# A change to a kernel

A Trainium2 kernel in raw Bass. Each change is traced through the code before it is run; then its result is given, and at the end why.

## The kernel

This version passes the check below. Parts that the changes do not touch are left out, as marked.

~~~python
import concourse.bass as bass
from concourse import mybir
from concourse.alu_op_type import AluOpType as ALU
from contextlib import ExitStack, contextmanager
import math
import numpy as np
F32 = mybir.dt.float32
F32R = mybir.dt.float32r
BF16 = mybir.dt.bfloat16
I32 = mybir.dt.int32
ACT = mybir.ActivationFunctionType
AX = mybir.AxisListType
P = 128
S, D, H = 1024, 512, 32
R, L, HALF = 128, 32, 32
NOPE, VD = 64, 128
I = 1376
G, HG = 8, 4
KR = 2 * HALF + L
KD = D // P
NS = S // P
QB = 512
NQB = S // QB
NC, IT = I // P, I % P
EPS_RMS, EPS_LN = 1e-6, 1e-5
FLOOR = 0.25
MASKED = -1e30
STEPS = [(qb, kt) for qb in range(NQB) for kt in range((qb + 1) * QB // P)]
# ... lines 29 to 31 left out
def softmax_scale():
    m = 0.1 * math.log(128.0) + 1.0
    return (NOPE + 2 * HALF) ** -0.5 * m * m
def width(qb, kt):
    return min(QB, (qb + 1) * QB - kt * P)
class Count:
    def __init__(self, handle):
        self.h, self.n = handle, 0
    def inc(self, ins, k=1):
        ins.then_inc(self.h, k)
        self.n += k
        return self.n
def build(nc, t, out):
    pe, act, dve, pool, sp = nc.tensor, nc.scalar, nc.vector, nc.gpsimd, nc.sync
    top = ExitStack()
    with top:
        def sem(name):
            return Count(top.enter_context(nc.semaphore(name)))
        def sb(name, shape, dt=F32, where=top, side=None):
            if side:
                return where.enter_context(nc.sbuf_tensor(name, shape, dt, side=side))
            return where.enter_context(nc.sbuf_tensor(name, shape, dt))
        s_seen = [sem("s_seen_pool"), sem("s_seen_sp"), sem("s_seen_dve")]
        def wait(eng, s, value, alone=False):
            eng.wait_ge(s.h, value)
            if not isinstance(value, int) and (alone or eng in (sp, pool)):
                eng.sem_inc(s_seen[(pool, sp, dve).index(eng)].h, 1)
        PS = top.enter_context(nc.psum_tensor("PS", [P, 8, 512], F32))
        ident = sb("ident", [P, P])
        ones = sb("ones", [P, P])
# ... lines 62 to 80 stand in the diff
        s_const.inc(pool.memset(eps[:, 1:2], EPS_LN))
        wait(pool, s_const, 4)
        s_const.inc(pool.affine_select(out=ident[:], in_=ident[:], compare_op=ALU.not_equal, fill=1.0,
                                       base=0, pattern=[[-1, P]], channel_multiplier=1))
        with ExitStack() as shared:
            KH = sb("KH", [P, S], F32R, shared)
            KL = sb("KL", [P, S], F32R, shared)
            V = sb("V", [P, NS, L], F32, shared)
            QNH = sb("QNH", [P, S], F32R, shared)
# ... lines 90 to 108 stand in the diff
        DI = sb("DI", [P, 2, D], I32)
# ... lines 110 to 328 stand in the diff
    WF = sb("WF", [P, 3 * P], F32, c)
    WH = sb("WH", [P, 3 * P], F32R, c)
# ... lines 331 to 341 stand in the diff
    s_wf = sem("s_wf")
    s_wh = sem("s_wh")
    s_wl = sem("s_wl")
    s_af = sem("s_af")
    s_ar = sem("s_ar")
    s_re = sem("s_re")
    s_th = sem("s_th")
    s_lh = sem("s_lh")
    s_tl = sem("s_tl")
    s_q = [sem(f"s_q{h}") for h in range(HG)]
    s_nm = sem("s_nm")
    s_nd = sem("s_nd")
    s_st = sem("s_st")
    s_p = sem("s_p")
    s_pv = sem("s_pv")
    s_o = sem("s_o")
    s_rd = sem("s_rd")
    s_no = sem("s_no")
    s_mk = sem("s_mk")
# ... lines 361 to 366 stand in the diff
    UM = HG * (NS + NS // 2) + 1
# ... lines 368 to 385 stand in the diff
    pool.sem_inc(s_wl.h, 1)
    pool.sem_inc(s_re.h, 1)
    pool.sem_inc(s_tl.h, 1)
    sp.sem_inc(s_nd.h, 16)
    for h in range(HG):
        sp.sem_inc(s_q[h].h, 48)
    act.sem_inc(s_p.h, 2)
    pe.sem_inc(s_pv.h, 3)
    pe.sem_inc(s_st.h, NPAIR)
    def load_weights(grp):
        s_w.inc(sp.dma_start(WP[:], t["wq_pe"][bass.ds(grp, 1)].rearrange("g p n -> (g p) n")), 16)
        s_w.inc(sp.dma_start(WN[:].rearrange("p h r -> p (h r)"),
                             t["wq_nope"][bass.ds(grp, 1)].rearrange("g p n -> (g p) n")), 16)
        s_w.inc(sp.dma_start(WK[:].rearrange("p h r -> p (h r)"),
                             t["wk"][bass.ds(grp, 1)].rearrange("g p n -> (g p) n")), 16)
    def send_queries(grp, par):
# ... lines 402 to 404 left out
        for h in range(HG):
            for b in range(3):
                s_q[h].inc(sp.dma_start(Q[b * 32:(b + 1) * 32, par, :, h, :].bitcast(F32),
                                        TQ[h * 32:(h + 1) * 32, b, :, :].bitcast(F32)), 16)
# ... lines 409 to 416 left out
    def queries(side, grp):
        def weights():
            n, bank = side.take()
            unit_of["weights"] = side.at
            wait(pe, s_w, 48 * (grp + 1))
            for h in range(HG):
                ins = pe.matmul(bank[:, h * L:(h + 1) * L], WN[:, h, :], WK[:, h, :], start=True, stop=True)
            s_af.inc(ins)
# ... lines 425 to 434 left out
        def project(block, hf):
            cols = slice(hf * 512, hf * 512 + 512)
            n, bank = side.take()
            wait(pe, s_wl, 1 + grp + 1)
            for k, (w, q) in enumerate(((WH, QNH), (WL, QNH), (WH, QNL))):
                ins = pe.matmul(bank, w[:, block * P:(block + 1) * P], q[:, cols], start=(k == 0), stop=(k == 2))
            s_af.inc(ins)
            return n, bank
        def even(hf):
            cols = slice(hf * 512, hf * 512 + 512)
            n, bank = project(0, hf)
# ... lines 446 to 449 left out
        def odd(hf):
            cols = slice(hf * 512, hf * 512 + 512)
            half = 2 * grp + hf
            n, bank = project(1, hf)
# ... lines 454 to 457 left out
            wait(pool, s_tl, half + 1)
            s_re.inc(pool.tensor_tensor(RE[:, 0, :], RT[:, 0, :], RT[:, 1, :], ALU.subtract))
            s_re.inc(pool.tensor_tensor(RE[:, 1, :], RT[:, 2, :], RT[:, 3, :], ALU.add))
        def latent(hf):
            cols = slice(hf * 512, hf * 512 + 512)
            n, bank = project(2, hf)
# ... lines 464 to 471 left out
        def split(hf):
            cols = slice(hf * 512, hf * 512 + 512)
            half = 2 * grp + hf
# ... lines 475 to 477 left out
            wait(act, s_re, 1 + 2 * half + 2)
            s_th.inc(act.activation(TQ[:, 0:2, 0, cols], RE[:], ACT.Copy))
            wait(pool, s_th, half + 1)
# ... lines 481 to 484 left out
    def maxima(side, grp, par):
        def part_of(h, qt, part):
            n, bank = side.take()
            wait(pe, s_q[h], 48 * (grp + 2))
            lo = part * 512
            w = min(512, (qt + 1) * P - lo)
            diagonal = (qt + 1) * P == lo + w
            ins = pe.matmul(bank[:, 0:w], Q[0:KR, par, 0, h, qt * P:(qt + 1) * P], KH[0:KR, lo:lo + w],
                            start=True, stop=not diagonal)
            if diagonal:
                ins = pe.matmul(bank[:, w - P:w], identb[:], maskb[:], start=False, stop=True)
            s_af.inc(ins)
            wait(dve, s_af, n + 1)
            dst = NMb[:, h, qt - NS // 2:qt - NS // 2 + 1] if part else NMa[:, h, qt:qt + 1]
            s_ar.inc(dve.tensor_reduce(dst, bank[:, 0:w], axis=AX.X, op=ALU.max, negate=True))
        def combine():
            wait(dve, s_ar, 2 + side.first + side.at)
            s_nm.inc(dve.tensor_tensor(NMa[:, :, NS // 2:], NMa[:, :, NS // 2:], NMb[:], ALU.min))
        def rows():
            n, bank = side.take()
# ... lines 505 to 515 left out
        work = []
# ... lines 517 to 522 left out
    def load_late():
        for h in range(HG):
            wait(sp, s_q[h], 48 * (G + 1))
        s_xr = g("s_xr")
# ... lines 527 to 530 left out
    def fold_values(side):
        MH, ML = g("MH"), g("ML")
        def fold(m):
            n, bank = side.take()
            wait(pe, s_wv, 16)
            wait(pe, s_wo[m % 2], 16 * (m // 2 + 1))
            for h in range(HG):
                ins = pe.matmul(bank[h * L:(h + 1) * L, :], WV[:, m, h, :], WO[m % 2][:, h, :], start=True, stop=True)
            s_af.inc(ins)
            if m + 2 < G:
                wait(sp, s_af, n + 1)
                load_wo(m + 2)
            wait(dve, s_af, n + 1)
            if m == 0:
                wait(dve, s_st, NPAIR * G)
            s_mh.inc(dve.tensor_copy(MH[:, m, :], bank))
            wait(dve, s_mh, m + 1)
            s_ar.inc(dve.tensor_tensor(ML[:, m, :], bank, MH[:, m, :].bitcast(F32), ALU.subtract))
        return [(0.06 + 0.1 * m, lambda m=m: fold(m), 1.3) for m in range(G)]
    def scores(grp, par, s, h):
        qb, kt = STEPS[s]
# ... lines 552 to 560 left out
        ks = slice(kt * P, (kt + 1) * P)
        dst = PS[:, h, 0:w]
        pe.matmul(dst, KH[:, ks], Q[:, par, 0, h, q0:q0 + w], start=True, stop=False)
        pe.matmul(dst, KL[:, ks], Q[:, par, 0, h, q0:q0 + w], start=False, stop=False)
        ins = pe.matmul(dst, KH[:, ks], Q[:, par, 1, h, q0:q0 + w], start=False, stop=not diagonal)
        if diagonal:
            ins = pe.matmul(PS[:, h, 0:P], maskb[:], identb[:], start=False, stop=True)
        if h % 2:
            s_st.inc(ins)
            wait(act, s_st, NPAIR + pair + 1)
            wait(act, s_pv, NSTEP * grp + s + 1)
            s_p.inc(act.activation(PR[:, s % 3, 2 * p:2 * p + 2, 0:w], PS[:, 2 * p:2 * p + 2, 0:w], ACT.Exp))
    def values(grp, s, bank):
        qb, kt = STEPS[s]
        w = width(qb, kt)
        if bank == 4:
            wait(pe, s_p, 2 + NPAIR * grp + 2 * s + 2)
            if kt == 0:
                wait(pe, s_o, 2 + 2 * (2 * grp + qb))
        for h in range(HG):
            ins = pe.matmul(PS[h * L:(h + 1) * L, bank, QB - w:QB], V[:, kt, :] if bank == 4 else ones[:, 0:L],
                            PR[:, s % 3, h, 0:w], start=(kt == 0), stop=(kt == (qb + 1) * QB // P - 1))
        if bank == 5:
            s_pv.inc(ins)
    def empty(grp, qb):
        wait(act, s_pv, 3 + NSTEP * grp + (4 if qb == 0 else NSTEP))
        wait(act, s_no, 1 + 2 * grp + qb)
        s_o.inc(act.activation(RD[:], PS[:, 5, :], ACT.Copy))
        s_o.inc(act.activation(out_of(grp, qb), PS[:, 4, :], ACT.Copy))
    def out_of(grp, qb):
        return attn[:, bass.ds(grp, 1), qb * QB:(qb + 1) * QB].rearrange("p g q -> p (g q)")
    def invert(grp, qb, n):
        wait(dve, s_o, 2 + 2 * (2 * grp + qb) + 1)
        ap = RD[:, n * P:(n + 1) * P]
        s_rd.inc(dve.reciprocal(ap, ap))
    def normalise(grp, qb):
# ... lines 597 to 609 stand in the diff
            load_weights(grp + 2)
        if with_maxima:
            send_queries(grp + 1, 1 - par)
            work += maxima(side, grp + 1, 1 - par)
        if with_queries:
            work += queries(side, grp + 2)
        elif with_maxima:
            load_late()
        total = sum(width(*STEPS[s]) for s in range(NSTEP))
        place = free = 0.0
        def advance(cost, everything=False):
            nonlocal place, free
            place += cost / total
            work.sort(key=lambda x: x[0])
            while work and (everything or max(work[0][0], free - SLACK) <= place):
                _, f, busy = work.pop(0)
                f()
                free = max(free, place) + busy / WINDOW_US
        for s in range(NSTEP + 1):
            if s < NSTEP:
                for h in range(HG):
                    scores(grp, par, s, h)
                    advance(3 * width(*STEPS[s]) / 16)
            if s > 0:
                if s == NSTEP:
                    advance(0, everything=True)
                for bank in (4, 5):
                    values(grp, s - 1, bank)
                    advance(width(*STEPS[s - 1]) / 8)
            if s == 4:
                empty(grp, 0)
                work += [(place + 0.03 * n, lambda n=n: invert(grp, 0, n), 0.9) for n in range(4)]
                work.append((place + 0.1, lambda: normalise(grp, 0), 0.0))
                if last:
                    work.append((place + 0.101, lambda: tiles_ready(0), 0.0))
        empty(grp, 1)
        for n in range(4):
            invert(grp, 1, n)
        normalise(grp, 1)
        if last:
            tiles_ready(1)
    load_weights(0)
    first = Side(0, 0)
    for _, f, _ in queries(first, 0):
        f()
    send_queries(0, 0)
# ... lines 656 to 664 stand in the diff
    window(G - 2, 0, True, False)
    window(G - 1, 1, False, False)
    wait(sp, s_nd, 16 * (G + 1))
    return dict(values=(s_pv, 3 + NSTEP * G), blocks=(s_no, 1 + 2 * G), folded=(s_ar, 2 + UQ + UNITS * G - UQ + G))
def phase_project(nc, t, c, sb, sem, wait, sh):
    pe, act, dve, pool, sp = nc.tensor, nc.scalar, nc.vector, nc.gpsimd, nc.sync
    g = lambda k: sh[k]
    PS, attn, gate_a, x1, h2H, h2L, MH, ML = map(g, ("PS", "attn", "gate_a", "x1", "h2H", "h2L", "MH", "ML"))
    stats, mv, rstd, eps, mod_col, ident, done = map(g, ("stats", "mv", "rstd", "eps", "mod_col", "ident", "done"))
    AH = sb("AH", [P, 2, G, P], F32R, c)
    AL = sb("AL", [P, 2, G, P], F32R, c)
    Y = sb("Y", [P, 2, D], F32, c)
    xn = sb("xn", [P, 2, D], F32, c)
    full = sb("full", [P, 2, KD, P], F32, c)
# ... lines 679 to 683 left out
    s_mv = sem("s_mv")
    s_sq = sem("s_sq")
    s_rs = sem("s_rs")
    s_xn = sem("s_xn")
    s_tr = sem("s_tr")
    s_full = sem("s_full")
    s_hi = sem("s_hi")
    s_lo = sem("s_lo")
    def load_chunk(ch, b, m_=P):
        for w, name in ((0, "gate_w"), (1, "up_w")):
            s_fw[b].inc(sp.dma_start(g("WI")[:, b, w, :, 0:m_], t[name][:, :, bass.ds(ch * P, m_)]), 16)
        s_fw[b].inc(sp.dma_start(g("DI")[0:m_, b, :], t["down_w"][bass.ds(ch * P, m_), :]), 16)
    s_fw = [sem("s_fw0"), sem("s_fw1")]
    for key in ("values", "blocks"):
        wait(sp, *done[key])
# ... lines 699 to 702 left out
    wait(pool, g("s_xr"), 16)
    for e, s in ((pe, s_y), (pe, s_tr), (dve, s_yr), (pool, s_yg), (act, s_full), (pool, s_lo)):
        e.sem_inc(s.h, 2)
    def convert(st, b):
        src = attn[:, :, bass.ds(st * P, P)]
        wait(act, g("s_tiles"), st + 1)
# ... lines 709 to 712 left out
    def products(st, b):
        wait(pe, s_al, st + 1)
        wait(pe, s_yr, st + 1)
        for n, (a, w) in enumerate(((AH, MH), (AL, MH), (AH, ML))):
            for grp in range(G):
                ins = pe.matmul(PS[:, b, :], a[:, b, grp, :], w[:, grp, :],
# ... lines 719 to 726 left out
    def tile_of(st):
        return x1[:, bass.ds(st, 1), :].rearrange("p n d -> p (n d)")
    def normalise(st, b):
        wait(dve, s_yg, 2 + st + 1)
        s_mv.inc(dve.bn_stats(stats[:, b, :], tile_of(st)))
        wait(dve, s_mv, 2 * st + 1, alone=True)
        s_mv.inc(dve.bn_aggr(mv[:, b, :], stats[:, b, :]))
        wait(act, s_mv, 2 * st + 2)
        s_sq.inc(act.activation(rstd[:, b:b + 1], mv[:, b, 1:2], ACT.Sqrt, bias=eps[:, 1:2]))
        wait(dve, s_sq, st + 1)
        s_rs.inc(dve.reciprocal(rstd[:, b:b + 1], rstd[:, b:b + 1]))
        wait(dve, s_rs, st + 1)
        wait(dve, s_tr, st + 1)
        s_xn.inc(dve.tensor_scalar(xn[:, b, :], tile_of(st), mv[:, b, 0:1], rstd[:, b:b + 1], ALU.subtract, ALU.mult))
    def modulate(st, b):
        wait(pe, s_xn, st + 1)
        wait(pe, s_full, st + 1)
        for d in range(KD):
            ins = pe.transpose(PS[:, 2 + b, d * P:(d + 1) * P], xn[:, b, d * P:(d + 1) * P], ident[:])
        s_tr.inc(ins)
        wait(act, s_tr, 2 + st + 1)
        wait(act, s_lo, st + 1)
        for d in range(KD):
            ins = act.activation(full[:, b, d, :], PS[:, 2 + b, d * P:(d + 1) * P], ACT.Identity,
                                 scale=mod_col[:, 2, d:d + 1], bias=mod_col[:, 3, d:d + 1])
        s_full.inc(ins)
        cols = bass.ds(st * P, P)
        wait(dve, s_full, 2 + st + 1)
        s_hi.inc(dve.tensor_copy(h2H[:, :, cols], full[:, b]))
        wait(pool, s_hi, st + 1)
        s_lo.inc(pool.tensor_tensor(h2L[:, :, cols], full[:, b], h2H[:, :, cols].bitcast(F32), ALU.subtract))
    def step(st, b, first=False, last=False):
        if not last:
            convert(st + 1, 1 - b)
        products(st, b)
        residual(st, b)
        if not first:
            modulate(st - 1, 1 - b)
        normalise(st, b)
    convert(0, 0)
    step(0, 0, first=True)
# ... lines 768 to 772 left out
    return dict(products=(s_y, 2 + NS), lo=s_lo, load_chunk=load_chunk, s_fw=s_fw)
def phase_ffn(nc, t, sb, sem, wait, sh, out):
    pe, act, dve, pool, sp = nc.tensor, nc.scalar, nc.vector, nc.gpsimd, nc.sync
    g = lambda k: sh[k]
    PS, gate_b, x1, h2H, h2L, ffn_s, WI, DI, Q, last = map(g, (
# ... lines 778 to 794 left out
    dve.sem_inc(s_hid.h, 2)
    pe.sem_inc(s_u.h, 2)
    def prepare(ch, turn, b, m_=P):
        wait(act, s_fw[b], 48 * (turn + 1))
# ... lines 799 to 809 left out
    def gate_up(ch, b, m_=P):
        wait(pe, s_l, ch + 1)
        wait(pe, s_hid, ch + 1)
        for w, s in ((0, s_g), (1, s_u)):
            for hf in range(2):
                if isinstance(ch, int) and ch == 0 and w == 0:
                    wait(pe, last["lo"], 2 + NS // 2 * (hf + 1))
# ... lines 817 to 824 left out
        s_sg.inc(act.activation(SG[0:m_, :].rearrange("p (b n) -> p b n", b=2), PS[0:m_, 4 * b:4 * b + 2, :], ACT.Silu,
                                scale=ffn_s[0:m_, 0:1]))
# ... lines 827 to 836 left out
    wait(act, *last["products"])
    wait(act, last["lo"], 2 + NS)
# ... lines 839 to 856 left out
    def part(hl, b):
        whole = Q[:, b, hl].rearrange("p h s -> p (h s)")
        lo = whole.shape[1] // 2 if b == 0 else 0
        return whole[:, lo:lo + NCH * P].rearrange("p (c n) -> p c n", n=P)
    HH, HL = [part(0, b) for b in range(2)], [part(1, b) for b in range(2)]
# ... lines 862 to 869 left out
    for e, s in ((pe, s_y), (dve, s_yr), (pool, s_ot)):
        e.sem_inc(s.h, 2)
    for s in s_st:
        sp.sem_inc(s.h, 16)
    def convert(st, b, rest):
        if not rest:
            wait(act, s_y, st + 1)
            src, dst, dst_lo = hid[:, :, bass.ds(st * P, P)], HH[b][:, 0:NC, :], HL[b][:, 0:NC, :]
        else:
            src, dst, dst_lo = hid_last[0:IT, bass.ds(st * P, P)], HH[b][0:IT, NC, :], HL[b][0:IT, NC, :]
# ... lines 880 to 882 left out
    def down(st, b):
        wait(pe, s_yr, st + 1)
        for rest, chunks in ((0, range(NC)), (1, (NC,))):
            wait(pe, s_hl, 2 * st + 1 + rest)
            k = IT if rest else P
            for n, (a, w) in enumerate(((HH, DH), (HL, DH), (HH, DL))):
                for ch in chunks:
                    ins = pe.matmul(PS[:, b, :], a[b][0:k, ch, :], w[0:k, ch, :],
# ... lines 891 to 895 left out
        s_yr.inc(dve.scalar_tensor_tensor(out=Y[:, b], in0=PS[:, b, :], scalar=ffn_s[:, 2:3], in1=gate_b[:],
                                          op0=ALU.mult, op1=ALU.mult))
# ... lines 898 to 902 left out
    wait(act, s_u, 2 + NC)
    wait(act, s_hid, 2 + NC)
# ... lines 905 to 911 left out
    with nc.Fori(0, NS // 2 - 1) as i:
# ... lines 913 to 917 left out
    for rest in range(2):
        convert(NS - 1, 1, rest)
    for b in range(2):
        down(NS - 2 + b, b)
        finish(NS - 2 + b, NS // 2 - 1, b)
    for b in range(2):
        wait(sp, s_st[b], 16 * (NS // 2 + 1))
    nc.all_engine_barrier()
def rotary_tables():
    dim, base, factor, orig = 2 * HALF, 10000.0, 128.0, 1024
# ... lines 928 to 931 left out
    ramp = np.clip((np.arange(dim // 2, dtype=np.float32) - low) / (hi - low), 0.0, 1.0)
    keep = 1.0 - ramp
    extra = 1.0 / base ** (np.arange(0, dim, 2, dtype=np.float32) / dim)
    inv = extra / factor * (1.0 - keep) + extra * keep
    freqs = np.outer(np.arange(S, dtype=np.float32), inv)
    return np.cos(freqs).astype(np.float32), np.sin(freqs).astype(np.float32)
def kernel(**inputs):
    import concourse.bacc as bacc
    from concourse.bass_utils import run_bass_kernel_spmd
    a = {k: np.asarray(v) for k, v in inputs.items()}
    cosT, sinT = (m.T for m in rotary_tables())
    wq = a["L0_attn_wq_b"].reshape(G, HG, NOPE + 2 * HALF, R)
    pe_rows = wq[:, :, NOPE:, :].reshape(G, HG, HALF, 2, R)
    wkv = a["L0_attn_wkv_b"].reshape(G, HG, NOPE + VD, L)
    ckv, kpe = a["L0_attn_wkv_a"][:L], a["L0_attn_wkv_a"][L:]
    wa = np.concatenate([a["L0_attn_wq_a"], kpe[0::2], kpe[1::2], ckv, kpe[1::2], kpe[0::2]], 0)
    chunks = lambda w: w.T.reshape(KD, P, -1).transpose(1, 0, 2)
    t = {
        "x": a["L0_attn_x"][0],
        "c": a["L0_c"].reshape(KD, P).T,
# ... lines 952 to 962 stand in the diff
        "wv": wkv[:, :, NOPE:, :].transpose(2, 0, 1, 3).reshape(VD, G * HG * L),
        "wo": a["L0_attn_wo"].reshape(D, G, HG, VD).transpose(1, 3, 2, 0).reshape(G, VD, HG * D),
        "gate_w": chunks(a["L0_ffn_gate_w"]),
        "up_w": chunks(a["L0_ffn_up_w"]),
        "down_w": a["L0_ffn_down_w"].T,
    }
    nc = bacc.Bacc("TRN2", target_bir_lowering=False, num_devices=1)
    arrays, aps = {}, {}
    for name, v in t.items():
        v = np.ascontiguousarray(v)
        arrays["in_" + name] = v
        aps[name] = nc.dram_tensor("in_" + name, v.shape, mybir.dt.from_np(v.dtype), kind="ExternalInput").ap()
    out = nc.dram_tensor("out_0", (S, D), F32, kind="ExternalOutput").ap()
    build(nc, aps, out)
    r = run_bass_kernel_spmd(nc, [arrays], core_ids=[0])
    return r.results[0]["out_0"].reshape(1, S, D)
~~~

## The check

Each version is built for the chip and then run in the instruction-level simulator with its race detector on. The run must end, and the outputs must be finite and agree with the reference within bounds. A version can fail by a data race, a semaphore race, a deadlock, NaN or inf, wrong values, a read of memory that it has not written, or a refusal by the build. The simulator fills memory that was never written with NaN and refuses most reads of bytes that still belong to an earlier tile. The race detector takes semaphore waits and drains, with what follows from them, as order. Queue order serves between TensorE's matmuls and transposes, except in the row-tile case below; on another engine it does not order a compute instruction's write after an earlier compute instruction's read, whatever the distance. It also counts as data races, when nothing orders them, two engines on one PSUM bank and 32-partition quadrant, reads included; two matmuls from different row tiles of one tiling mode into one bank and quadrant; and two Pool instructions in which different Q7 cores both read or both write the same 16 partitions, the cores being counted from each operand's start partition. A wait on an engine's compute instruction covers its earlier compute instructions. Most reads of SBUF or PSUM bytes last written under another tensor's name are refused, padding included.

## Change 1, to the kernel above

~~~diff
--- before.py
+++ after.py
@@ -62,19 +62,27 @@
         gate_a = sb("gate_a", [P, D])
         gate_b = sb("gate_b", [P, D])
         lnq = sb("lnq", [P, 1])
-        lnkv = sb("lnkv", [P, 1])
+        cT = sb("cT", [P, KD])
+        silu_c = sb("silu_c", [P, KD])
         ffn_s = sb("ffn_s", [P, 3])
         mod_col = sb("mod_col", [P, 4, KD])
         eps = sb("eps", [P, 2])
         stats = sb("stats", [P, NS, 6])
         mv = sb("mv", [P, NS, 2])
         rstd = sb("rstd", [P, NS])
-        wide = sb("wide", [P, NC, S])
-        attn = wide[:, 0:G, :]
-        s_const, s_small, s_x = sem("s_const"), sem("s_small"), sem("s_x")
-        s_out = sem("s_out")
-        def barrier():
-            nc.all_engine_barrier()
+        Q = sb("Q", [P, 2, 2, HG, S], F32R, top, "right")
+        TQ = sb("TQ", [P, 3, 2, S], F32R, top, "right")
+        x1 = TQ[:, 0:2].bitcast(F32).rearrange("p b l (n d) -> p (b l n) d", d=D)
+        wo_slot = TQ[:, 2].bitcast(F32)
+        MH = Q[:, 0, 0].rearrange("p h (n d) -> p (h n) d", d=D)
+        ML = Q[:, 0, 1].rearrange("p h (n d) -> p (h n) d", d=D)
+        h2H, h2L = Q[:, 1, 0], Q[:, 1, 1]
+        s_const, s_small = sem("s_const"), sem("s_small")
+        s_k1 = sem("s_k1")
+        s_scb = sem("s_scb")
+        s_ql = sem("s_ql")
+        s_xr = sem("s_xr")
+        s_tiles = sem("s_tiles")
         s_const.inc(pool.memset(ident[:], 0.0))
         s_const.inc(pool.memset(ones[:], 1.0))
         s_const.inc(pool.memset(eps[:, 0:1], EPS_RMS))
@@ -90,19 +98,14 @@
             QNL = sb("QNL", [P, S], F32R, shared)
             cos = sb("cos", [P, S], F32, shared)
             sin = sb("sin", [P, S], F32, shared)
+            PR = sb("PR", [P, 3, HG, QB], F32, shared)
+            RD = sb("RD", [P, QB], F32, shared)
+            scb = RD[:].rearrange("p (k n) -> p k n", k=KD)
+            load_mod, mod_columns, mod_rows, s_wm, s_m, s_mc = modulations(nc, t, None, sb, sem, wait, locals())
             with ExitStack() as c:
                 phase_inputs(nc, t, c, sb, sem, wait, locals())
-            barrier()
-            Q = sb("Q", [P, 2, 2, HG, S], F32R, top, "right")
-            TQ = sb("TQ", [P, 3, 2, S], F32R, top, "right")
-            flat = lambda ap: ap.rearrange("p a b -> p (a b)")
-            wo_slot = TQ[:, 2].bitcast(F32)
-            x1 = TQ[:, 0:2].bitcast(F32).rearrange("p b l (n d) -> p (b l n) d", d=D)
-            MH = Q[:, 0, 0].rearrange("p h (n d) -> p (h n) d", d=D)
-            ML = Q[:, 0, 1].rearrange("p h (n d) -> p (h n) d", d=D)
-            h2H, h2L = Q[:, 1, 0], Q[:, 1, 1]
-            s_xr = sem("s_xr")
-            s_tiles = sem("s_tiles")
+            wide = sb("wide", [P, NC, S], F32, top, "right")
+            attn = wide[:, 0:G, :]
             with ExitStack() as c:
                 done = phase_attention(nc, t, c, sb, sem, wait, locals())
         WI = sb("WI", [P, 2, 2, KD, P], I32)
@@ -110,219 +113,218 @@
         with ExitStack() as c:
             last = phase_project(nc, t, c, sb, sem, wait, locals())
         phase_ffn(nc, t, sb, sem, wait, locals(), out)
-def normalise_transpose(nc, c, sb, sem, wait, tag, x, ready, mod, outH, outL, sh):
-    pe, act, dve, pool = nc.tensor, nc.scalar, nc.vector, nc.gpsimd
-    PS, ident, mv, stats, rstd, mod_col, eps = (sh[k] for k in ("PS", "ident", "mv", "stats", "rstd", "mod_col", "eps"))
-    xn = sb("xn" + tag, [P, NS, D], F32, c)
-    full = sb("hfull" + tag, [P, 2, 512], F32, c)
-    s_mv, s_sq, s_rs, s_xn, s_tr, s_full, s_hi, s_lo = (sem(n + tag) for n in (
-        "s_mv", "s_sq", "s_rs", "s_xn", "s_tr", "s_full", "s_hi", "s_lo"))
-    for st in range(NS):
-        ready(dve, st)
-        s_mv.inc(dve.bn_stats(stats[:, st, :], x[:, st, :]))
-        wait(dve, s_mv, s_mv.n)
-        s_mv.inc(dve.bn_aggr(mv[:, st, :], stats[:, st, :]))
-        if st % 4 == 3:
-            half = slice(st - 3, st + 1)
-            wait(act, s_mv, s_mv.n)
-            s_sq.inc(act.activation(rstd[:, half], mv[:, half, 1], ACT.Sqrt, bias=eps[:, 1:2]))
-            wait(dve, s_sq, s_sq.n)
-            s_rs.inc(dve.reciprocal(rstd[:, half], rstd[:, half]))
-            wait(dve, s_rs, s_rs.n)
-            for k in range(st - 3, st + 1):
-                s_xn.inc(dve.tensor_scalar(xn[:, k, :], x[:, k, :], mv[:, k, 0:1], rstd[:, k:k + 1],
-                                           ALU.subtract, ALU.mult))
-    for n in range(2 * KD):
-        hf, d = divmod(n, KD)
-        wait(pe, s_xn, 4 * (hf + 1))
-        for k in range(4):
-            ins = pe.transpose(PS[:, n, k * P:(k + 1) * P], xn[:, 4 * hf + k, d * P:(d + 1) * P], ident[:])
-        s_tr.inc(ins)
-        cols = slice(hf * 512, hf * 512 + 512)
-        wait(act, s_tr, s_tr.n)
-        mod(act)
-        if n >= 2:
-            wait(act, s_lo, n - 1)
-        s_full.inc(act.activation(full[:, n % 2, :], PS[:, n, :], ACT.Identity,
-                                  scale=mod_col[:, sh["which"], d:d + 1], bias=mod_col[:, sh["which"] + 1, d:d + 1]))
-        wait(dve, s_full, n + 1)
-        s_hi.inc(dve.tensor_copy(outH[:, d, cols], full[:, n % 2, :]))
-        wait(pool, s_hi, n + 1)
-        s_lo.inc(pool.tensor_tensor(outL[:, d, cols], full[:, n % 2, :], outH[:, d, cols].bitcast(F32), ALU.subtract))
-    return s_hi, s_lo, s_tr, s_full
 def phase_inputs(nc, t, c, sb, sem, wait, sh):
     pe, act, dve, pool, sp = nc.tensor, nc.scalar, nc.vector, nc.gpsimd, nc.sync
     g = lambda k: sh[k]
     PS, ident, ones, KH, KL, V, QNH, QNL, cos, sin = map(g, ("PS", "ident", "ones", "KH", "KL", "V", "QNH", "QNL", "cos", "sin"))
-    gate_a, gate_b, lnq, lnkv, ffn_s, mod_col, eps = map(g, (
-        "gate_a", "gate_b", "lnq", "lnkv", "ffn_s", "mod_col", "eps"))
-    s_const, s_small = g("s_const"), g("s_small")
-    x = sb("x_in", [P, NS, D], F32, c)
-    cT = sb("cT", [P, 3, KD], F32, c)
-    wm = sb("wm", [P, 2, KD, D], F32, c)
-    WA = sb("WA", [P, KD, R + KR + 2 * HALF], F32, c)
-    WAH = sb("WAH", [P, KD, R + KR + 2 * HALF], F32R, c)
-    WAL = sb("WAL", [P, KD, R + KR + 2 * HALF], F32R, c)
-    hH = sb("hH", [P, KD, S], F32R, c)
-    hL = sb("hL", [P, KD, S], F32R, c)
-    tmp = sb("tmp", [P, 3, 512], F32, c)
-    swap_sin = sb("swap_sin", [2 * HALF, S], F32, c)
-    KF = sb("KF", [P, S], F32, c)
-    scb = sb("scb", [P, KD, P], F32, c)
-    s_xt = [sem(f"s_xt{i}") for i in range(NS)]
-    s_wm = [sem(f"s_wm{i}") for i in range(6)]
+    lnq, ffn_s, mod_col, eps, Q, PR, x, scb = map(g, ("lnq", "ffn_s", "mod_col", "eps", "Q", "PR", "x1", "scb"))
+    stats, mv, rstd, s_const, s_small = map(g, ("stats", "mv", "rstd", "s_const", "s_small"))
+    ROWS = R + KR + 2 * HALF
+    KV = R + 2 * HALF
+    cT, silu_c = g("cT"), g("silu_c")
+    WA = sb("WA", [P, KD, ROWS], F32, c, "right")
+    WAH = sb("WAH", [P, KD, ROWS], F32R, c, "right")
+    WAL = sb("WAL", [P, KD, ROWS], F32R, c, "right")
+    xn = sb("xn1", [P, 2, D], F32, c, "right")
+    full = sb("full1", [P, 2, KD, P], F32, c, "right")
+    hH = sb("hH", [P, 2, KD, P], F32R, c, "right")
+    hL = sb("hL", [P, 2, KD, P], F32R, c, "right")
+    rope_k = sb("rope_k", [P, NS, 2, 2 * HALF], F32, c, "right")
+    lnkv = sb("lnkv", [P, L], F32, c, "right")
+    squares = sb("squares", [P, 2, R + L], F32, c, "right")
+    ms = sb("ms", [P, 2, 2], F32, c, "right")
+    rms = sb("rms", [P, 2, 2], F32, c, "right")
+    qn = sb("qn", [P, 2, R], F32, c, "right")
+    rot = sb("rot", [P, 2, 2, 2 * HALF], F32, c, "right")
+    key = sb("key", [P, 2, KR], F32, c, "right")
+    s_xh = [sem("s_xh0"), sem("s_xh1")]
+    s_wm = g("s_wm")
     s_wa, s_rope = sem("s_wa"), sem("s_rope")
-    s_small.inc(sp.dma_start(cT[:, 0, :], t["c"]), 16)
+    s_small.inc(sp.dma_start(cT[:], t["c"]), 16)
     xt = t["x"].rearrange("(n p) d -> p n d", p=P)
-    for st in range(NS):
-        s_xt[st].inc(act.dma_start(x[:, st, :], xt[:, st, :]), 16)
-    for b, k in enumerate((1, 0)):
-        s_wm[b].inc(sp.dma_start(wm[:, b, :, :], t["wmod"][k]), 16)
-    s_wa.inc(sp.dma_start(WA[:], t["wa"]), 16)
-    s_small.inc(sp.dma_start(lnq[:], t["lnq"]), 16)
-    s_small.inc(sp.dma_start(lnkv[2 * HALF:KR, :], t["lnkv"]), 16)
-    s_small.inc(sp.dma_start(ffn_s[:], t["ffn_s"]), 16)
+    for hf in range(2):
+        half = slice(hf * NS // 2, (hf + 1) * NS // 2)
+        s_xh[hf].inc(act.dma_start(x[:, half, :], xt[:, half, :]), 16)
+    load_mod = g("load_mod")
+    load_mod(0)
+    load_mod(1)
+    s_wa.inc(act.dma_start(WA[:], t["wa"]), 16)
+    for dst, name in ((lnq, "lnq"), (lnkv, "lnkv"), (ffn_s, "ffn_s")):
+        s_small.inc(sp.dma_start(dst[:], t[name]), 16)
+    s_rope.inc(sp.dma_start(rope_k[:], t["rope_k"]), 16)
+    load_mod(2)
     s_rope.inc(sp.dma_start(cos[:], t["cos"]), 16)
     s_rope.inc(sp.dma_start(sin[:], t["sin"]), 16)
-    s_rope.inc(sp.dma_start(swap_sin[:], t["swap_sin"]), 16)
+    s_k1 = g("s_k1")
+    wait(pool, s_const, 5)
+    for rows, value in [(KH[KR:, :], 0.0), (KL[KR:, :], 0.0), (KH[KR:KR + 1, :], 1.0)] + [
+            (Q[KR:, par, hl], 0.0) for par in range(2) for hl in range(2)]:
+        s_k1.inc(pool.memset(rows.bitcast(F32), value))
+        wait(pool, s_k1, s_k1.n)
     s_c = sem("s_c")
+    wait(act, s_const, 5)
     wait(act, s_small, 64)
-    s_c.inc(act.activation(cT[:, 1, :], cT[:, 0, :], ACT.Silu))
+    s_c.inc(act.activation(silu_c[:], cT[:], ACT.Silu))
+    s_mv, s_sq, s_rs, s_xn = (sem(n) for n in ("s_mv1", "s_sq1", "s_rs1", "s_xn1"))
+    tile_of = lambda st: x[:, bass.ds(st, 1), :].rearrange("p n d -> p (n d)")
+    one = lambda ap, st: ap[:, bass.ds(st, 1)]
+    N2 = NS // 2
+    for hf in range(2):
+        half = slice(hf * N2, (hf + 1) * N2)
+        wait(dve, s_xh[hf], 16)
+        for st in range(hf * N2, (hf + 1) * N2):
+            s_mv.inc(dve.bn_stats(stats[:, st, :], x[:, st, :]))
+            wait(dve, s_mv, s_mv.n)
+            s_mv.inc(dve.bn_aggr(mv[:, st, :], stats[:, st, :]))
+        wait(act, s_mv, NS * (hf + 1))
+        s_sq.inc(act.activation(rstd[:, half], mv[:, half, 1], ACT.Sqrt, bias=eps[:, 1:2]))
+        wait(dve, s_sq, hf + 1)
+        s_rs.inc(dve.reciprocal(rstd[:, half], rstd[:, half]))
     wait(dve, s_small, 64)
     wait(dve, s_const, 5)
-    dve.tensor_scalar(lnq[:], lnq[:], softmax_scale(), None, ALU.mult)
     wait(dve, s_c, 1)
     for k in range(KD):
-        last = dve.tensor_scalar(scb[:, k, :], ones[:], cT[:, 1, k:k + 1], None, ALU.mult)
-    s_scb = sem("s_scb")
-    s_scb.inc(last)
-    s_m, s_mc = sem("s_m"), sem("s_mc")
-    ORDER = [1, 0, 4, 3, 2, 5]
+        last = dve.tensor_scalar(scb[:, k, :], ones[:], silu_c[:, k:k + 1], None, ALU.mult)
+    g("s_scb").inc(last)
+    dve.tensor_scalar(lnq[:], lnq[:], softmax_scale(), None, ALU.mult)
     wait(pe, s_const, 5)
-    wait(pe, s_scb, 1)
-    for n, which in enumerate(ORDER):
-        b = n % 2
-        if n >= 2:
-            wait(sp, s_m, n - 1)
-            s_wm[n].inc(sp.dma_start(wm[:, b, :, :], t["wmod"][which]), 16)
-        wait(pe, s_wm[n], 16)
-        if n < 4:
-            for d in range(KD):
-                for k in range(KD):
-                    ins = pe.matmul(PS[:, 7, 8 * n + d:8 * n + d + 1], wm[:, b, k, d * P:(d + 1) * P], cT[:, 1, k:k + 1],
-                                    start=(k == 0), stop=(k == KD - 1))
-            s_m.inc(ins)
-            wait(dve, s_m, n + 1)
-            dst = mod_col[:, n, :]
-            src = PS[:, 7, 8 * n:8 * n + KD]
-            s_mc.inc(dve.tensor_scalar(dst, src, 1.0 if n % 2 == 0 else 0.0, None, ALU.add))
-            wait(pe, s_mc, n + 1)
-        else:
-            for k in range(KD):
-                ins = pe.matmul(PS[:, n, :], scb[:, k, :], wm[:, b, k, :], start=(k == 0), stop=(k == KD - 1))
-            s_m.inc(ins)
-            wait(dve, s_m, n + 1)
-            s_mc.inc(dve.tensor_copy(tmp[:, 0, :], PS[:, n, :]))
-            wait(dve, s_mc, s_mc.n)
-            dst = gate_a if n == 4 else gate_b
-            s_mc.inc(dve.tensor_scalar(tmp[:, 1, :], tmp[:, 0, :], -1.0, None, ALU.mult))
-            wait(dve, s_mc, s_mc.n)
-            s_mc.inc(dve.tensor_tensor(tmp[:, 1, :], tmp[:, 0, :], tmp[:, 1, :], ALU.max))
-            wait(dve, s_mc, s_mc.n)
-            s_mc.inc(dve.tensor_scalar(tmp[:, 1, :], tmp[:, 1, :], FLOOR, None, ALU.max))
-            s_mc.inc(dve.tensor_scalar(tmp[:, 0, :], tmp[:, 0, :], 0.0, 2.0, ALU.is_ge, ALU.mult))
-            wait(dve, s_mc, s_mc.n)
-            s_mc.inc(dve.scalar_tensor_tensor(out=dst[:], in0=tmp[:, 0, :], scalar=-1.0, in1=tmp[:, 1, :],
-                                              op0=ALU.add, op1=ALU.mult))
-            wait(pe, s_mc, s_mc.n)
-            wait(dve, s_mc, s_mc.n)
-    s_wah = sem("s_wah")
+    wait(pe, s_c, 1)
+    for n in range(2):
+        g("mod_columns")(n, PS[:, 6 + n, 0:KD])
+    s_wah, s_wal = sem("s_wah"), sem("s_wal")
     wait(act, s_wa, 16)
     s_wah.inc(act.activation(WAH[:], WA[:], ACT.Copy))
     wait(pool, s_wah, 1)
-    s_wal = sem("s_wal")
     s_wal.inc(pool.tensor_tensor(WAL[:], WA[:], WAH[:].bitcast(F32), ALU.subtract))
-    s_hi, s_lo, s_tr, s_full = normalise_transpose(
-        nc, c, sb, sem, wait, "1", x, lambda e, st: wait(e, s_xt[st], 16), lambda e: wait(e, s_mc, 4), hH, hL,
-        dict(sh, which=0))
-    s_pj, s_sq, s_ss, s_rt, s_inv, s_kv = (sem(n) for n in ("s_pj", "s_sqr", "s_ss", "s_rt", "s_inv", "s_kv"))
-    s_ev = sem("s_ev")
+    s_tr = sem("s_tr1")
+    s_full = sem("s_full1")
+    s_hi = sem("s_hi1")
+    s_lo = sem("s_lo1")
+    s_pj = sem("s_pj")
+    s_ss = sem("s_ss")
+    s_rt = sem("s_rt")
+    s_inv = sem("s_inv")
+    s_cr = sem("s_cr")
+    s_kr = sem("s_kr")
+    s_t2 = sem("s_t2")
+    s_qh = sem("s_qh")
+    s_ql = g("s_ql")
+    for e, s in ((pe, s_tr), (act, s_full), (pool, s_lo), (pe, s_pj), (dve, s_cr), (pe, s_t2), (dve, s_ql)):
+        e.sem_inc(s.h, 2)
+    wait(act, g("s_mc"), 2)
     wait(pe, s_wal, 1)
-    wait(pe, s_full, 2 * KD)
-    for hf in range(2):
-        cols = slice(hf * 512, hf * 512 + 512)
-        wait(pe, s_lo, KD * (hf + 1))
-        for bank, lo, m in ((hf, 0, R), (2 + hf, R, KR), (4 + hf, R + KR, 2 * HALF)):
-            for n, (w, h) in enumerate(((WAH, hH), (WAL, hH), (WAH, hL))):
-                for k in range(KD):
-                    ins = pe.matmul(PS[0:m, bank, :], w[:, k, lo:lo + m], h[:, k, cols],
-                                    start=(n == 0 and k == 0), stop=(n == 2 and k == KD - 1))
-            s_pj.inc(ins)
-    lat = slice(2 * HALF, KR)
-    rot = slice(0, 2 * HALF)
     wait(dve, s_rope, 48)
-    for hf in range(2):
-        cols = slice(hf * 512, hf * 512 + 512)
-        wait(act, s_pj, 3 * hf + 1)
-        if hf:
-            wait(act, s_kv, 1)
-        s_sq.inc(act.activation(tmp[:, 0, :], PS[:, hf, :], ACT.Square))
-        wait(act, s_pj, 3 * hf + 2)
-        s_sq.inc(act.activation(tmp[lat, 1, :], PS[lat, 2 + hf, :], ACT.Square))
-        wait(pe, s_sq, 2 * hf + 1)
-        if hf:
-            wait(pe, s_rt, 2)
-        s_ss.inc(pe.matmul(PS[:, 6, :], ones[:], tmp[:, 0, :], start=True, stop=True))
-        wait(pe, s_sq, 2 * hf + 2)
-        s_ss.inc(pe.matmul(PS[lat, 7, :], ones[lat, 0:L], tmp[lat, 1, :], start=True, stop=True))
-        wait(act, s_ss, 2 * hf + 1)
-        s_rt.inc(act.activation(tmp[:, 0, :], PS[:, 6, :], ACT.Sqrt, scale=1.0 / R, bias=eps[:, 0:1]))
-        wait(act, s_ss, 2 * hf + 2)
-        s_rt.inc(act.activation(tmp[lat, 1, :], PS[lat, 7, :], ACT.Sqrt, scale=1.0 / L, bias=eps[lat, 0:1]))
-        wait(dve, s_rt, 2 * hf + 1)
-        s_inv.inc(dve.reciprocal(tmp[:, 0, :], tmp[:, 0, :]))
-        wait(dve, s_rt, 2 * hf + 2)
-        s_inv.inc(dve.reciprocal(tmp[lat, 1, :], tmp[lat, 1, :]))
-        wait(dve, s_inv, 2 * hf + 2)
-        if hf:
-            wait(dve, s_kv, 2)
-        s_ev.inc(dve.tensor_tensor(tmp[:, 2, :], PS[:, hf, :], tmp[:, 0, :], ALU.mult))
-        wait(dve, s_ev, s_ev.n)
-        s_ev.inc(dve.tensor_copy(QNH[:, cols], tmp[:, 2, :]))
-        wait(dve, s_ev, s_ev.n)
-        s_ev.inc(dve.tensor_tensor(QNL[:, cols], tmp[:, 2, :], QNH[:, cols].bitcast(F32), ALU.subtract))
-        s_ev.inc(dve.scalar_tensor_tensor(out=KF[lat, cols], in0=PS[lat, 2 + hf, :], scalar=lnkv[lat, :],
-                                          in1=tmp[lat, 1, :], op0=ALU.mult, op1=ALU.mult))
-        wait(dve, s_ev, s_ev.n)
-        s_ev.inc(dve.tensor_tensor(tmp[rot, 2, :], PS[rot, 2 + hf, :], cos[rot, cols], ALU.mult))
-        wait(dve, s_pj, 3 * hf + 3)
-        s_ev.inc(dve.tensor_tensor(tmp[rot, 0, :], PS[rot, 4 + hf, :], swap_sin[:, cols], ALU.mult))
-        wait(dve, s_ev, s_ev.n)
-        s_kv.inc(dve.tensor_tensor(KF[rot, cols], tmp[rot, 2, :], tmp[rot, 0, :], ALU.add))
-        wait(dve, s_kv, s_kv.n)
-        s_kv.inc(dve.tensor_copy(KH[0:KR, cols], KF[0:KR, cols]))
-        wait(dve, s_kv, s_kv.n)
-        s_kv.inc(dve.tensor_tensor(KL[0:KR, cols], KF[0:KR, cols], KH[0:KR, cols].bitcast(F32), ALU.subtract))
-    s_k1 = sem("s_k1")
-    s_k1.inc(dve.memset(KH[KR:, :].bitcast(F32), 0.0))
-    s_k1.inc(dve.memset(KL[KR:, :].bitcast(F32), 0.0))
-    wait(dve, s_k1, 2)
-    s_k1.inc(dve.memset(KH[KR:KR + 1, :].bitcast(F32), 1.0))
-    wait(pe, s_kv, 6)
-    wait(pe, s_inv, 4)
-    wait(pe, s_rt, 4)
-    for kt in range(NS):
-        ins = pe.transpose(PS[:, 6, kt * L:(kt + 1) * L], KF[lat, kt * P:(kt + 1) * P], ident[lat, lat])
-    s_v = sem("s_v")
-    s_v.inc(ins)
-    wait(dve, s_v, 1)
-    s_k1.inc(dve.tensor_copy(V[:].rearrange("p n l -> p (n l)"), PS[:, 6, 0:NS * L]))
-    wait(dve, s_k1, 4)
+    wait(dve, s_rs, 2)
+    def modulate(st, b):
+        wait(dve, s_tr, st + 1)
+        s_xn.inc(dve.tensor_scalar(xn[:, b, :], tile_of(st), one(mv, st)[:, 0, 0:1], one(rstd, st),
+                                   ALU.subtract, ALU.mult))
+        wait(pe, s_xn, st + 1)
+        wait(pe, s_full, st + 1)
+        for d in range(KD):
+            ins = pe.transpose(PS[:, b, d * P:(d + 1) * P], xn[:, b, d * P:(d + 1) * P], ident[:])
+        s_tr.inc(ins)
+        wait(act, s_tr, 2 + st + 1)
+        wait(act, s_lo, st + 1)
+        for d in range(KD):
+            ins = act.activation(full[:, b, d, :], PS[:, b, d * P:(d + 1) * P], ACT.Identity,
+                                 scale=mod_col[:, 0, d:d + 1], bias=mod_col[:, 1, d:d + 1])
+        s_full.inc(ins)
+        wait(dve, s_full, 2 + st + 1)
+        wait(dve, s_pj, st + 1)
+        s_hi.inc(dve.tensor_copy(hH[:, b], full[:, b]))
+        wait(pool, s_hi, st + 1)
+        s_lo.inc(pool.tensor_tensor(hL[:, b], full[:, b], hH[:, b].bitcast(F32), ALU.subtract))
+    def project(st, b):
+        wait(pe, s_lo, 2 + st + 1)
+        wait(pe, s_cr, st + 1)
+        bank = PS[:, 2 + b, :]
+        for n, (h, w) in enumerate(((hH, WAH), (hL, WAH), (hH, WAL))):
+            for k in range(KD):
+                ins = pe.matmul(bank[:, 0:ROWS], h[:, b, k, :], w[:, k, :], start=(n == 0 and k == 0),
+                                stop=(n == 2 and k == KD - 1))
+        s_pj.inc(ins)
+        wait(act, s_pj, 2 + st + 1)
+        wait(act, s_inv, st + 1)
+        s_ss.inc(act.activation(squares[:, b, 0:R], bank[:, 0:R], ACT.Square, accum_out=ms[:, b, 0:1]))
+        s_ss.inc(act.activation(squares[:, b, R:], bank[:, KV:KV + L], ACT.Square, accum_out=ms[:, b, 1:2]))
+        wait(act, s_ss, 2 * st + 2)
+        s_rt.inc(act.activation(rms[:, b, 0:1], ms[:, b, 0:1], ACT.Sqrt, scale=1.0 / R, bias=eps[:, 0:1]))
+        s_rt.inc(act.activation(rms[:, b, 1:2], ms[:, b, 1:2], ACT.Sqrt, scale=1.0 / L, bias=eps[:, 0:1]))
+        wait(dve, s_rt, 2 * st + 2)
+        s_inv.inc(dve.reciprocal(rms[:, b, :], rms[:, b, :]))
+        wait(dve, s_t2, st + 1)
+        dve.tensor_tensor(rot[:, b, 0, :], bank[:, R:KV], one(rope_k, st)[:, 0, 0, :], ALU.mult)
+        dve.tensor_tensor(rot[:, b, 1, :], bank[:, KV + L:ROWS], one(rope_k, st)[:, 0, 1, :], ALU.mult)
+        wait(dve, s_inv, 2 + st + 1)
+        dve.tensor_scalar(qn[:, b, :], bank[:, 0:R], rms[:, b, 0:1], None, ALU.mult)
+        s_cr.inc(dve.scalar_tensor_tensor(out=key[:, b, 2 * HALF:], in0=bank[:, KV:KV + L], scalar=rms[:, b, 1:2],
+                                          in1=lnkv[:], op0=ALU.mult, op1=ALU.mult))
+        wait(dve, s_cr, 2 + st + 1)
+        dve.tensor_copy(one(V, st)[:, 0, :], key[:, b, 2 * HALF:])
+        s_kr.inc(dve.tensor_tensor(key[:, b, 0:2 * HALF], rot[:, b, 0, :], rot[:, b, 1, :], ALU.add))
+    def turn(st, b):
+        cols = bass.ds(st * P, P)
+        wait(pe, s_kr, st + 1)
+        wait(pe, s_ql, st + 1)
+        bank = PS[:, 4 + b, :]
+        pe.transpose(bank[:, 0:P], qn[:, b, :], ident[:])
+        s_t2.inc(pe.transpose(bank[0:KR, P:2 * P], key[:, b, :], ident[:]))
+        wait(act, s_t2, 2 + st + 1)
+        act.activation(QNH[:, cols], bank[:, 0:P], ACT.Copy)
+        s_qh.inc(act.activation(KH[0:KR, cols], bank[0:KR, P:2 * P], ACT.Copy))
+        wait(dve, s_qh, st + 1)
+        dve.tensor_tensor(QNL[:, cols], bank[:, 0:P], QNH[:, cols].bitcast(F32), ALU.subtract)
+        s_ql.inc(dve.tensor_tensor(KL[0:KR, cols], bank[0:KR, P:2 * P], KH[0:KR, cols].bitcast(F32), ALU.subtract))
+    def step(st, b):
+        modulate(st, b)
+        project(st - 1, 1 - b)
+        turn(st - 2, b)
+    dve.sem_inc(s_inv.h, 2)
+    modulate(0, 0)
+    modulate(1, 1)
+    project(0, 0)
+    with nc.Fori(0, (NS - 2) // 2) as i:
+        step(2 * i + 2, 0)
+        step(2 * i + 3, 1)
+    project(NS - 1, 1)
+    turn(NS - 2, 0)
+    turn(NS - 1, 1)
+def modulations(nc, t, c, sb, sem, wait, sh):
+    pe, act, dve, sp = nc.tensor, nc.scalar, nc.vector, nc.sync
+    PR, mod_col, silu_c, scb = (sh[k] for k in ("PR", "mod_col", "silu_c", "scb"))
+    ORDER = [1, 0, 4, 3, 2, 5]
+    s_wm = [sem(f"s_wm{i}") for i in range(6)]
+    s_m = sem("s_m")
+    s_mc = sem("s_mc")
+    def load_mod(n):
+        if n >= 3:
+            wait(sp, s_m, n - 2)
+        s_wm[n].inc(sp.dma_start(PR[:, n % 3], t["wmod"][ORDER[n]]), 16)
+    def mod_columns(n, dst):
+        wait(pe, s_wm[n], 16)
+        wait(pe, s_mc, max(n - 1, 0))
+        for d in range(KD):
+            for k in range(KD):
+                ins = pe.matmul(dst[:, d:d + 1], PR[:, n % 3, k, d * P:(d + 1) * P], silu_c[:, k:k + 1],
+                                start=(k == 0), stop=(k == KD - 1))
+        s_m.inc(ins)
+        wait(dve, s_m, n + 1)
+        s_mc.inc(dve.tensor_scalar(mod_col[:, n, :], dst, 1.0 if n % 2 == 0 else 0.0, None, ALU.add))
+    def mod_rows(n, bank, dst):
+        wait(pe, s_wm[n], 16)
+        wait(pe, s_mc, max(n - 1, 0))
+        for k in range(KD):
+            ins = pe.matmul(bank, scb[:, k, :], PR[:, n % 3, k, :], start=(k == 0), stop=(k == KD - 1))
+        s_m.inc(ins)
+        wait(dve, s_m, n + 1)
+        s_mc.inc(dve.tensor_copy(dst[:], bank))
+    return load_mod, mod_columns, mod_rows, s_wm, s_m, s_mc
 def phase_attention(nc, t, c, sb, sem, wait, sh):
     pe, act, dve, pool, sp = nc.tensor, nc.scalar, nc.vector, nc.gpsimd, nc.sync
     g = lambda k: sh[k]
     PS, ident, ones, KH, KL, V, QNH, QNL, cos, sin = map(g, ("PS", "ident", "ones", "KH", "KL", "V", "QNH", "QNL", "cos", "sin"))
-    lnq, attn, Q, TQ = g("lnq"), g("attn"), g("Q"), g("TQ")
+    lnq, attn, Q, TQ, PR, RD = map(g, ("lnq", "attn", "Q", "TQ", "PR", "RD"))
     WP = sb("WP", [P, 2 * P], F32, c)
     WN = sb("WN", [NOPE, HG, R], F32, c)
     WK = sb("WK", [NOPE, HG, L], F32, c)
@@ -331,11 +333,9 @@
     WL = sb("WL", [P, 3 * P], F32R, c)
     RT = sb("RT", [P, 4, 512], F32, c)
     RE = sb("RE", [P, 2, 512], F32, c)
-    PR = sb("PR", [P, 3, HG, QB], F32, c)
     NMa = sb("NMa", [P, HG, NS], F32, c)
     NMb = sb("NMb", [P, HG, NS // 2], F32, c)
     NM = sb("NM", [HG * NS, P], F32R, c)
-    RD = sb("RD", [P, QB], F32, c)
     identb = sb("identb", [P, P], BF16, c)
     maskb = sb("maskb", [P, P], BF16, c)
     s_w = sem("s_w")
@@ -361,6 +361,7 @@
     s_wo = [sem("s_wo0"), sem("s_wo1")]
     s_wv = sem("s_wv")
     s_mh = sem("s_mh")
+    s_gt = sem("s_gt")
     WO = [RT[:], g("wo_slot").rearrange("p l (n d) -> p (l n) d", d=D)]
     WV = RE[:].rearrange("p a (g h l) -> p (a g) h l", h=HG, l=L)
     UQ = 1 + 3 * NQB
@@ -368,18 +369,18 @@
     UNITS = UQ + UM
     unit_of = {}
     NPAIR = 2 * NSTEP
-    for par in range(2):
-        for hl in range(2):
-            s_mk.inc(dve.memset(Q[KR:, par, hl].bitcast(F32), 0.0))
     s_mk.inc(pool.memset(identb[:], 0.0))
     s_mk.inc(pool.memset(maskb[:], 0.0))
-    wait(pool, s_mk, 6)
+    wait(pool, s_mk, 2)
     s_mk.inc(pool.affine_select(out=identb[:], in_=identb[:], compare_op=ALU.not_equal, fill=1.0, base=0,
                                 pattern=[[-1, P]], channel_multiplier=1))
     s_mk.inc(pool.affine_select(out=maskb[:], in_=maskb[:], compare_op=ALU.is_ge, fill=MASKED, base=0,
                                 pattern=[[-1, P]], channel_multiplier=1))
-    wait(pe, s_mk, 8)
-    wait(sp, s_mk, 8)
+    wait(pe, s_mk, 4)
+    wait(pe, g("s_k1"), 7)
+    wait(sp, g("s_k1"), 7)
+    wait(pe, g("s_ql"), 2 + NS)
+    wait(pe, g("s_scb"), 1)
     dve.sem_inc(s_ar.h, 2)
     act.sem_inc(s_o.h, 2)
     pool.sem_inc(s_no.h, 1)
@@ -597,13 +598,25 @@
         wait(pool, s_o, 2 + 2 * (2 * grp + qb) + 2)
         wait(pool, s_rd, 4 * (2 * grp + qb + 1))
         s_no.inc(pool.tensor_tensor(out_of(grp, qb), out_of(grp, qb), RD[:], ALU.mult))
+    def floor_gate(gate):
+        size, twice = cos[:, 0:D], cos[:, D:2 * D]
+        s_gt.inc(dve.scalar_tensor_tensor(out=size, in0=gate[:], scalar=-1.0, in1=gate[:], op0=ALU.mult, op1=ALU.max))
+        s_gt.inc(dve.tensor_scalar(twice, gate[:], 0.0, 2.0, ALU.is_ge, ALU.mult))
+        wait(dve, s_gt, s_gt.n)
+        s_gt.inc(dve.tensor_scalar(size, size, FLOOR, None, ALU.max))
+        wait(dve, s_gt, s_gt.n)
+        s_gt.inc(dve.scalar_tensor_tensor(out=gate[:], in0=twice, scalar=-1.0, in1=size, op0=ALU.add, op1=ALU.mult))
+        wait(dve, s_gt, s_gt.n)
     def tiles_ready(qb):
         wait(pool, s_no, 1 + 2 * (G - 1) + qb + 1)
         pool.sem_inc(g("s_tiles").h, QB // P)
     def window(grp, par, with_maxima, with_queries):
         last = not with_maxima
         side = Side(UQ + UNITS * (grp + 1) - (UQ if last else 0), UNITS % 2 if last else UQ % 2)
-        work = fold_values(side) if last else []
+        work = []
+        if last:
+            work = fold_values(side) + [(0.3 + 0.3 * n, lambda gate=gate: floor_gate(gate), 2.5)
+                                        for n, gate in enumerate((g("gate_a"), g("gate_b")))]
         if with_queries:
             wait(sp, s_wf, grp + 2)
             wait(sp, s_af, UQ + UNITS * grp + unit_of["weights"])
@@ -656,9 +669,16 @@
     ahead = Side(UQ, UQ % 2)
     wait(sp, s_wf, 1)
     load_weights(1)
+    for n in (3, 4, 5):
+        g("load_mod")(n)
+    mod_columns, mod_rows, gates = g("mod_columns"), g("mod_rows"), (g("gate_a"), g("gate_b"))
     work = maxima(ahead, 0, 0) + queries(ahead, 1)
+    work += [(0.2 + 0.05 * n, lambda n=n: mod_columns(n, PS[:, 2 + n, 0:KD]), 0.0) for n in (2, 3)]
+    work += [(0.4 + 0.1 * n, lambda n=n: mod_rows(4 + n, PS[:, 4 + n, :], gates[n]), 0.0) for n in (0, 1)]
     for _, f, _ in sorted(work, key=lambda x: x[0]):
         f()
+    wait(pe, g("s_mc"), 6)
+    wait(act, g("s_mc"), 6)
     with nc.Fori(0, (G - 2) // 2) as i:
         window(2 * i, 0, True, True)
         window(2 * i + 1, 1, True, True)
@@ -952,11 +972,12 @@
         "wmod": a["L0_wmod"].reshape(KD, P, 6, D).transpose(2, 1, 0, 3),
         "wa": chunks(wa),
         "lnq": a["L0_attn_q_a_ln_w"].reshape(R, 1),
-        "lnkv": a["L0_attn_kv_a_ln_w"].reshape(L, 1),
+        "lnkv": np.tile(a["L0_attn_kv_a_ln_w"], (P, 1)),
         "ffn_s": np.tile(np.concatenate([a["L0_ffn_gate_s"], a["L0_ffn_up_s"], a["L0_ffn_down_s"]]), (P, 1)),
         "cos": np.tile(cosT, (4, 1)),
         "sin": np.tile(sinT, (4, 1)),
-        "swap_sin": np.concatenate([-sinT, sinT], 0),
+        "rope_k": np.stack([np.concatenate([cosT, cosT]).T, np.concatenate([-sinT, sinT]).T], 1)
+                  .reshape(NS, P, 2, 2 * HALF).transpose(1, 0, 2, 3),
         "wq_pe": pe_rows.transpose(0, 4, 3, 1, 2).reshape(G, R, 2 * P),
         "wq_nope": wq[:, :, :NOPE, :].transpose(0, 2, 1, 3).reshape(G, NOPE, HG * R),
         "wk": wkv[:, :, :NOPE, :].transpose(0, 2, 1, 3).reshape(G, NOPE, HG * L),
~~~

### Trace

**Step 1, the hunks in order.**
- Top: `lnkv`, `s_x`, `s_out` and `barrier` go. `cT` and `silu_c` come. `Q`, `TQ` and their views move up. `s_k1`, `s_scb`, `s_ql` and `s_tiles` are made early.
- Shared: `PR` and `RD` move into `shared`, `scb` is a view of `RD`, and `wide` is allocated on the right after the inputs.
- `phase_inputs` is rewritten as a token-major pipeline over PSUM banks 0 to 5. Banks 6 and 7 serve `mod_columns`.
- `modulations`: `PR` slots `n % 3`, with `s_wm`, `s_m`, `s_mc`.
- Attention: `s_mk` falls to 4, and waits on `s_k1`, `s_ql` and `s_scb` are added. `floor_gate` uses `cos` as scratch with `s_gt`. Late modulations use banks 4 and 5.
- Host: `lnkv` is tiled and `rope_k` replaces `swap_sin`.

**Step 2, space in attention.** Small top tensors take about 5528 B, `Q` 65536, `TQ` 24576. Shared is six of 4096, `V` 1024, `PR` 24576 and `RD` 2048, so 52224. `wide` is 40960. The attention tensors are 1024+2048+512+4608+8192+4096+128+64+512+256+256 = 21696. The sum is 210520 B against about 212,800, so it fits. The input tensors take about 38560 B on the right, below `wide`'s size, so the left attention tensors lie clear of them.

**Step 3, initial counts.** `s_const` reaches 5, `s_small` 4*16 = 64, `s_rope` 48. `s_k1` counts 3+4 = 7, each followed by `wait(pool, s_k1, s_k1.n)`. `s_mv` gives 8 per half against `NS * (hf + 1)`. All match.

**Step 4, `modulate`.** At st=2, `wait(dve, s_tr, 3)` frees `xn[0]`, `wait(pe, s_full, 3)` frees bank 0, and `wait(act, s_lo, 3)` frees `full[0]`. `wait(dve, s_pj, 3)` frees `hH[0]`, and the pool write of `hL` follows through `s_hi`. At st=7 slot 1 needs tile 5, which is finished earlier in every queue.

**Step 5, `project`.** Is `rms[:, b]` overwritten while the scalar reads of tile st-2 remain? `wait(act, s_inv, st + 1)` covers the reciprocal only. But act also waits `s_pj` 2+st+1, and that matmul waited `s_cr` st+1, which follows both reads. `rot`, `qn` and `key` are guarded by `wait(dve, s_t2, st + 1)`, and that transpose waited `s_kr`. In bank 2+b the act squares precede the vector reads through `s_rt`. The same-engine reads of `rms` and `key` have waits on `s_inv` and `s_cr`, as the Trainium skill's VectorE page demands for read-after-write.

**Step 6, `turn` and the layout.** Column ranges are 0:128 query, 128:192 rope, 192:224 latent, 224:288 swapped. These match `wa`, and `rope_k` reshapes to [128, 8, 2, 64]. Bank 4+b is read by act, then by the vector engine after `s_qh`. The loop gives st=2..7, then `project(7)`, `turn(6)`, `turn(7)`, so `s_ql` ends at 10 = `2 + NS`.

**Step 7, late modulations.** `load_mod(5)` blocks sp until `s_m` is 3. `mod_columns(2)` needs `s_wm[2]`, already issued, and `s_mc` ≥ 1. `load_weights(1)` stands before it. Bank 4 goes from columns 2 to rows 4 after `s_mc` ≥ 3, and bank 5 after ≥ 4. `PR` and `RD` are first reused by act after `wait(act, g("s_mc"), 6)`. No cycle shows.

**Step 8, the removed barrier.** Does the first write of `attn` race with input-phase reads in those bytes? Act writes after `s_pv`. The matmuls behind it follow `wait(pe, g("s_ql"), 2 + NS)`, which follows every input-phase access. `TQ` over `x1` is covered by the same chain.

**Step 9, inside `floor_gate`.** The first two ops read `gate`. The clamp, the final multiply and the next call each follow a wait on `s_gt.n`. The value is (2·[g≥0]−1)·max(|g|, 0.25), correct. The old reads of `cos` by queries are long finished.

**Step 10, who takes the bytes of `cos` next?** Relative to `KH`, `cos` lies at 4096+4096+1024+4096+4096 = 17408 to 21504. After `shared` closes, `WI` takes 0 to 8192, `DI` 8192 to 12288, `AH` 12288 to 20480. So `AH[:, 1]`, 16384 to 20480, covers all of `size` and half of `twice`. Previously nothing touched `cos` in the last window; now the vector engine reads and writes it there.

**Step 11, is act's write of `AH[:, 1]` ordered after the second `floor_gate`?** `step(0, 0, first=True)` calls `convert(1, 1)`, whose printed wait is `wait(act, g("s_tiles"), st + 1)`, i.e. 2. `tiles_ready(0)` alone supplies 4.
- Its key: at s=4, place is (0.75*1792 + 0.25*1280)/4608 = 0.36, so the key is 0.46, before `gate_b` at 0.6. `normalise(grp, 0)` and its four inverts also sort before 0.6.
- `empty(G-1, 1)` makes act wait `s_no` 16, again block 0, and the final `s_pv`, a matmul.
- Do the matmuls wait for `gate_b`? `fold(5)` at 0.56 precedes it; `fold(6)` at 0.66 and `fold(7)` at 0.76 follow. With two side banks, `fold(7)` would need only the `s_ar` of `fold(5)`. `Side.take` is not printed.
- The final inverts lead to `s_rd`, pool and `tiles_ready(1)`, which act needs only from tile 4.

Pool itself waited the last `s_rd`, so its work is ordered. Act shows no such edge. The Trainium skill's architecture page says engines run in parallel unless a semaphore stands between them.

**Step 12, what is unseen.** Lines 699 to 702 and 709 to 712 are left out, and a wait by act on `folded` or `blocks` there would close this. The printed uses of `done` put `values` and `blocks` on sp only.

**Step 13, weighing.** The input pipeline and the modulation reuse close on printed waits. The open place is the `cos` scratch under `AH[:, 1]`, with no printed edge from the second `floor_gate` to act's conversion of tile 1. The forecast is a data race there, tempered by the omitted lines.

Verdict before the run: it fails with a data race (chance of passing: 42 in 100).

### Result

The version passed the check.

## Why change 1 passed

A near version failed with a data race:

~~~text
PsumBankConflict: PSUM bank conflict (core 0): DVE READ(PS) and the earlier PE WRITE(PS) both use PSUM bank 7, partitions 0-31, and nothing orders them: the earlier instruction is PE instruction #25 and engine DVE is only synchronized with PE instructions through #16.
Prior Instruction I-160 :  PE Matmult out=[dt.float32@PS_set+3594:[[4096, 128], [1, 1]]] in=[dt.float32@silu_c_set:[[4, 128], [1, 1]], dt.float32@PR_set+2304:[[6144, 128], [1, 128]]] start_tensor_calc=True stop_tensor_calc=False tile_size=(128, 128) tile_position=(0, 0) 
[cut]
~~~

From that version to this one (the hunks that bear on the fault; 2 others are left out):

~~~diff
--- before.py
+++ after.py
@@ -191,5 +191,5 @@
     wait(pe, s_c, 1)
     for n in range(2):
-        g("mod_columns")(n, PS[:, 7, 8 * n:8 * n + KD])
+        g("mod_columns")(n, PS[:, 6 + n, 0:KD])
     s_wah, s_wal = sem("s_wah"), sem("s_wal")
     wait(act, s_wa, 16)
@@ -304,4 +304,5 @@
     def mod_columns(n, dst):
         wait(pe, s_wm[n], 16)
+        wait(pe, s_mc, max(n - 1, 0))
         for d in range(KD):
             for k in range(KD):
@@ -313,4 +314,5 @@
     def mod_rows(n, bank, dst):
         wait(pe, s_wm[n], 16)
+        wait(pe, s_mc, max(n - 1, 0))
         for k in range(KD):
             ins = pe.matmul(bank, scb[:, k, :], PR[:, n % 3, k, :], start=(k == 0), stop=(k == KD - 1))
@@ -672,6 +674,6 @@
     mod_columns, mod_rows, gates = g("mod_columns"), g("mod_rows"), (g("gate_a"), g("gate_b"))
     work = maxima(ahead, 0, 0) + queries(ahead, 1)
-    work += [(0.2 + 0.05 * n, lambda n=n: mod_columns(n, PS[:, 4, 8 * n:8 * n + KD]), 0.0) for n in (2, 3)]
-    work += [(0.4 + 0.1 * n, lambda n=n: mod_rows(4 + n, PS[:, n, :], gates[n]), 0.0) for n in (0, 1)]
+    work += [(0.2 + 0.05 * n, lambda n=n: mod_columns(n, PS[:, 2 + n, 0:KD]), 0.0) for n in (2, 3)]
+    work += [(0.4 + 0.1 * n, lambda n=n: mod_rows(4 + n, PS[:, 4 + n, :], gates[n]), 0.0) for n in (0, 1)]
     for _, f, _ in sorted(work, key=lambda x: x[0]):
         f()
~~~

The easiest place to break was the pair of early `mod_columns` calls. In the near version both used bank 7 through `PS[:, 7, 8 * n:8 * n + KD]`. The message's PE write is at offset 3594 = 7·512 + 10, so n = 1, d = 2. It is PE instruction #25 = 16 + 8 + 1, while DVE was synchronized only through #16, the last matmul of n = 0. The DVE reader is the n = 0 `tensor_scalar`: its `wait(dve, s_m, n + 1)` covers just those 16, while the n = 1 reader would be synchronized through #32. Separate columns do not help: the check, and the Trainium skill's PSUM page, forbid two engines on one bank and quadrant with nothing to keep their accesses apart.

Here `PS[:, 6 + n, 0:KD]` gives each call its own bank. The added `wait(pe, s_mc, max(n - 1, 0))` is 0 for n = 0 and 1, so the bank split alone protects them.

Later, `PS[:, 2 + n, 0:KD]` puts columns 2 and 3 in banks 4 and 5, and `PS[:, 4 + n, :]` reuses those banks for rows. The waits of 3 and 4 on `s_mc` order each reuse after the DVE read. `wait(pe, g("s_ql"), 2 + NS)` keeps both clear of `turn`, which also used banks 4 and 5.

On a chip. No chip run of this version is shown, and a pass in the simulator leaves that open.

The trace in hindsight. Step 13 went wrong. Steps 10 and 11 placed `size, twice = cos[:, 0:D], cos[:, D:2 * D]` under `AH[:, 1]`, found no printed edge to act, and step 13 made that absence a race, although step 12 said the deciding waits could not be seen. What the print did show is `folded=(s_ar, 2 + UQ + UNITS * G - UQ + G)`, returned beside the two keys whose waits are printed. `fold(6)` and `fold(7)` sort after the second `floor_gate` at 0.6, so a wait on that count would cover it. The pass shows no race reported there; which line orders it is not printed.

Step 10 was also incomplete: `AL[:, 0]`, bytes 20480 to 24576, covers the other half of `twice`.

Step 1 named banks 6 and 7 but no step asked whether the n = 1 matmuls could meet the n = 0 read. Step 7 did close banks 4 and 5 correctly.

To carry over. When small matmul results are evacuated by another engine, check that consecutive results lie in different PSUM banks or 32-partition quadrants, or that something orders the read and the next matmul, such as a wait by either one for the other; disjoint columns of one bank are not enough.
